# A change to a kernel

A Trainium2 kernel in Tile for eight cores. Each change is traced through the code before it is run; then its result is given, and at the end why.

## The reference

~~~python
import numpy as np
import jax
import jax.numpy as jnp
def _softmax(x, axis=-1):
    return jax.nn.softmax(x, axis=axis)
def _gelu(x):
    return jax.nn.gelu(x, approximate=True)
def _silu(x):
    return jax.nn.silu(x)
def _sigmoid(x):
    return jax.nn.sigmoid(x)
def _layernorm(x, axis=-1, eps=1e-05):
    m = jnp.mean(x, axis=axis, keepdims=True)
    v = jnp.var(x, axis=axis, keepdims=True)
    return (x - m) / jnp.sqrt(v + eps)
def _scatter_add(tgt, idx, src, axis=0):
    return tgt.at[idx].add(src)
def _segment_sum(src, seg, n):
    return jax.ops.segment_sum(src, seg, n)
kernel_name = 'mk_adj_resnorm_d2_adj_r2_4374d4'
def setup_float32(seed: int=0):
    np.random.seed(seed)
    _w = jnp.asarray
    def _rec_inputs():
        import jax
        import jax.numpy as jnp
        _gk = jax.random.key(0)
        x = 7.22e-05 + 1 * jax.random.normal(jax.random.fold_in(_gk, 1), (1354, 512), jnp.float32)
        _a = jax.random.bernoulli(jax.random.fold_in(_gk, 2), 0.0118168, (1354, 1354))
        _a = jnp.logical_or(_a, jnp.eye(1354, dtype=bool))
        _af = _a.astype(jnp.float32)
        _af = _af * jax.random.uniform(jax.random.fold_in(_gk, 3), (1354, 1354), jnp.float32, 0.05, 1)
        adj = _af
        return (x, adj)
    x, adj = _rec_inputs()
    def _L0_gnn_setup():
        import jax, jax.numpy as jnp
        import numpy as np
        N = 4096
        IN_FEATURES = 512
        OUT_FEATURES = 512
        key = jax.random.key(0)
        k_x, k_adj, k_w, k_b = jax.random.split(key, 4)
        x = jax.random.normal(k_x, (N, IN_FEATURES), dtype=jnp.float32)
        adj = jax.random.uniform(k_adj, (N, N), dtype=jnp.float32)
        stdv = 1.0 / np.sqrt(OUT_FEATURES)
        weight = jax.random.uniform(k_w, (IN_FEATURES, OUT_FEATURES), dtype=jnp.float32, minval=-stdv, maxval=stdv)
        bias = jax.random.uniform(k_b, (OUT_FEATURES,), dtype=jnp.float32, minval=-stdv, maxval=stdv)
        return {'x': x, 'adj': adj, 'weight': weight, 'bias': bias}
    _L0_gnn_all = _L0_gnn_setup()
    _L0_gnn_in = {k: v for k, v in _L0_gnn_all.items() if k in ('weight', 'bias')}
    del _L0_gnn_all
    def _L1_gnn_setup():
        import jax, jax.numpy as jnp
        import numpy as np
        N = 4096
        D = 512
        def adjacent_mat(adj):
            adj = adj + jnp.eye(adj.shape[0], dtype=adj.dtype)
            deg = jnp.sum(adj, axis=1)
            dinv = jnp.where(deg > 0, deg ** (-0.5), 0.0).astype(adj.dtype)
            return dinv[:, None] * adj * dinv[None, :]
        key = jax.random.key(0)
        k1, k2 = jax.random.split(key)
        x = jax.random.normal(k1, (N, D), dtype=jnp.float32)
        Coefficient2 = 1e-08 * jnp.ones((N, N), dtype=jnp.float32)
        A = jax.random.uniform(k2, (N, N), dtype=jnp.float32)
        return {'x': x, 'Coefficient2': Coefficient2, 'A': A}
    _L1_gnn_all = _L1_gnn_setup()
    _L1_gnn_in = {k: v for k, v in _L1_gnn_all.items() if k in ()}
    del _L1_gnn_all
    return {'x': x, 'adj': adj, 'L0_gnn_weight': _L0_gnn_in['weight'], 'L0_gnn_bias': _L0_gnn_in['bias']}
def reference_float32(x, adj, L0_gnn_weight, L0_gnn_bias):
    import jax
    import jax.numpy as jnp
    def _L0_gnn_ref(x, adj, weight, bias):
        import jax, jax.numpy as jnp
        import numpy as np
        N = 4096
        IN_FEATURES = 512
        OUT_FEATURES = 512
        support = jnp.matmul(x, weight)
        output = jnp.matmul(adj, support)
        return output + bias
    def _L1_gnn_ref(x, Coefficient2, A):
        import jax, jax.numpy as jnp
        import numpy as np
        N = 4096
        D = 512
        def adjacent_mat(adj):
            adj = adj + jnp.eye(adj.shape[0], dtype=adj.dtype)
            deg = jnp.sum(adj, axis=1)
            dinv = jnp.where(deg > 0, deg ** (-0.5), 0.0).astype(adj.dtype)
            return dinv[:, None] * adj * dinv[None, :]
        A_c = jax.lax.stop_gradient(A)
        adj = adjacent_mat((A_c + A_c.T) * 0.5)
        y = Coefficient2 @ adj
        y = y @ x
        return y
    x = _layernorm(x + _L0_gnn_ref(x, adj, L0_gnn_weight, L0_gnn_bias), axis=-1)
    x = _layernorm(x + _L1_gnn_ref(x, adj, adj), axis=-1)
    return x
_drawn_inputs = setup_float32
def setup_float32(seed=0):
    import zlib
    import numpy as np
    out = dict(_drawn_inputs(seed))
    spreads = {}
    factors = {}
    for name, (base, spread) in spreads.items():
        noise = np.random.default_rng([zlib.crc32(name.encode()), seed]).standard_normal(out[name].shape)
        drawn = base * np.exp(spread * noise) if base else spread * noise
        out[name] = jnp.asarray(drawn.astype(out[name].dtype))
    for name, factor in factors.items():
        out[name] = (out[name] * factor).astype(out[name].dtype)
    return out
def setup_inputs():
    return {k: jnp.asarray(v).astype(jnp.bfloat16) for k, v in setup_float32(0).items()}
def reference(**inputs):
    out = reference_float32(**{k: v.astype(jnp.float32) for k, v in inputs.items()})
    return jax.tree.map(lambda v: v.astype(jnp.bfloat16), out)
~~~

## The kernel

This version passes the check below.

~~~python
from concourse import mybir
import concourse.bass as bass
from concourse.masks import make_identity
from concourse.libnrt import PhysicalAddress, get_dma_mask_from_physical, logical_to_physical_core_id
ACT = mybir.ActivationFunctionType
ALU = mybir.AluOpType
AX = mybir.AxisListType
N = 1354
D = 512
H = 256
L = 171
ST = 169
MT = [(0, 128), (128, 43)]
KN = [128] * 10 + [88]
CH = [slice(0, H), slice(H, D)]
QW = 128
CQ = [slice(QW * c, QW * c + QW) for c in range(4)]
def input_shard_spec():
    return {}
def kernel(tc, ins, outs):
    nc = tc.nc
    bf = mybir.dt.bfloat16
    f32 = mybir.dt.float32
    A, x, W, b = ins["adj"], ins["x"], ins["L0_gnn_weight"], ins["L0_gnn_bias"]
    out = outs[0]
    G = [list(range(8))]
    def dram(h, off, dims):
        return bass.AP(tensor=h[:, :].tensor, offset=off, ap=[list(d) for d in dims])
    def sub(t, off, dims):
        a = t[:]
        return bass.AP(tensor=a.tensor, offset=a.offset + off, ap=[list(a.ap[0])] + [list(d) for d in dims])
    with (
        tc.sbuf_pool(name="sb", bufs=1) as sb,
        tc.psum_pool(name="ps", bufs=1) as ps,
    ):
        def pt_bank():
            return ps.tile([128, 512], f32, name="pt", bufs=2)
        def pu_bank():
            return ps.tile([128, 512], f32, name="pu", bufs=6)
        def pair(nm, dt, w=D):
            return [sb.tile([m, w], dt, name=f"{nm}{i}") for i, (_, m) in enumerate(MT)]
        arow = [sb.tile([128, N], bf, name=f"arow{i}") for i in range(2)]
        xrow1 = sb.tile([128, D], bf, name="xrow1")
        xm = sb.tile([128, 8, D], bf, name="xm")
        xt = sb.tile([128, 2, D], bf, name="xt")
        xz = sb.tile([128, D], bf, name="xz")
        acol = sb.tile([128, 10, L], bf, name="acol")
        acolz = sb.tile([88, L], bf, name="acolz")
        ws = [sb.tile([128, 2, D], bf, name=f"ws{j}") for j in range(2)]
        e0 = sb.tile([128, 128], bf, name="e0")
        pad = sb.tile([88, 7], f32, name="pad")
        mkz = sb.tile([88, 1], f32, name="mkz")
        mask = mkz[:]
        cm = sb.tile([128, 8], f32, name="cm")
        ones = sb.tile([128, 128], bf, name="ones")
        epst = sb.tile([128, 1], f32, name="epst")
        warm = sb.tile([128, 1], f32, name="warm")
        ident = sb.tile([128, 128], bf, name="ident")
        idt = sb.tile([128, 129], bf, name="idt")
        id1 = sb.tile([128, 44], bf, name="id1")
        idb = sb.tile([128, 43], bf, name="idb")
        arp = [sb.tile([128, 3, 128], bf, name=f"arp{i}") for i in range(2)]
        art = sb.tile([128, 10, L], bf, name="art")
        artz = sb.tile([88, L], bf, name="artz")
        asum = sb.tile([128, 10, L], bf, name="asum")
        asumz = sb.tile([88, L], bf, name="asumz")
        ut = sb.tile([128, 4, L], bf, name="ut")
        one_f = sb.tile([128, 1], f32, name="one_f")
        csum = sb.tile([128, 11, 2], f32, name="csum")
        junk = sb.tile([43, N], bf, name="junk")
        rsum = sb.tile([128, 2], f32, name="rsum")
        cpx = sb.tile([128, 8, 2], f32, name="cpx")
        cpy = sb.tile([43, 8, 2], f32, name="cpy")
        dd = sb.tile([128, 2], f32, name="dd")
        dg = sb.tile([128, 2], f32, name="dg")
        dinv = sb.tile([128, 2], f32, name="dinv")
        pen = sb.tile([128, 2], f32, name="pen")
        dhalf = sb.tile([128, 2], f32, name="dhalf")
        x1 = [sb.tile([128, D], bf, name=f"x1{i}") for i in range(2)]
        zr = pair("zr", bf)
        zd = pair("zd", f32)
        tr = pair("tr", bf)
        orow = pair("or", bf)
        Z, T = [[[sb.tile([128, 8, QW], bf, name=f"{nm}m{c}") for c in range(4)],
                 [sb.tile([128, 2, H], bf, name=f"{nm}t{h}") for h in range(2)],
                 [sb.tile([88, H], bf, name=f"{nm}z{h}") for h in range(2)]] for nm in "zt"]
        o0 = [sb.tile([128, 8, H], bf, name=f"o0{k}") for k in range(2)]
        o1 = sb.tile([43, 8, D], bf, name="o1")
        shared = [t[:] for fam in (Z, T) for ts in fam for t in ts] + [o0[0][:], o0[1][:], o1[:], cpx[:], cpy[:]]
        with (
            tc.collective(replica_groups=G, shared_outs=shared, sems=18) as cc,
            tc.manual_schedule(),
        ):
            xv = x[:1352, :].rearrange("(r l) f -> l r f", r=8)
            nc.scalar.dma_start(out=xm[:, 0:2, :], in_=xv[0:128, 0:2, :])
            pid = nc.sync.partition_id()
            pid_pe = nc.tensor.partition_id()
            pid_act = nc.scalar.partition_id()
            nc.vector.memset(ones[:], 1.0)
            nc.vector.memset(arow[1][:], 0.0)
            nc.vector.memset(epst[:], 1e-5)
            nc.vector.memset(xrow1[:], 0.0)
            nc.vector.memset(xz[64:], 0.0)
            nc.sync.dma_start(out=arow[0][:, 0:680], in_=A[bass.ds(pid * ST, 128), 0:680])
            nc.scalar.dma_start(out=arow[1][:43], in_=A[bass.ds(pid_act * ST + 128, 43), :])
            nc.sync.dma_start(out=arow[0][:, 680:N], in_=A[bass.ds(pid * ST, 128), 680:N])
            nc.sync.dma_start(out=xm[:, 2:5, :], in_=xv[0:128, 2:5, :])
            nc.sync.dma_start(out=xm[:, 5:8, :], in_=xv[0:128, 5:8, :])
            nc.sync.dma_start(out=xt[:].rearrange("p k f -> p (k f)"), in_=dram(x, 128 * D, [[ST * D, 8], [2 * D, 16], [1, 2 * D]]))
            nc.sync.dma_start(out=xz[:88], in_=dram(x, 160 * D, [[ST * D, 8], [D, 11], [1, D]]))
            nc.sync.dma_start(out=xz[96:97], in_=b[:].unsqueeze(0))
            for j in range(2):
                nc.sync.dma_start(out=ws[j][:], in_=W[256 * j:256 * j + 256, :].rearrange("(k p) f -> p k f", p=128))
            nc.sync.dma_start(out=xrow1[:43], in_=x[bass.ds(pid * ST + 128, 43), :])
            nc.vector.memset(one_f[:], 1.0)
            nc.vector.memset(e0[:], 0.0)
            nc.vector.memset(e0[96:97], 1.0)
            nc.vector.memset(rsum[:], 0.0)
            nc.vector.memset(dd[:], 0.0)
            nc.scalar.activation(warm[:], epst[:], ACT.Sqrt)
            make_identity(nc, ident[:])
            nc.gpsimd.memset(pad[:], 1.0)
            nc.gpsimd.affine_select(out=pad[:], in_=pad[:], compare_op=ALU.is_ge, fill=0.0, base=-9, pattern=[[-11, 7]], channel_multiplier=1)
            nc.gpsimd.affine_select(out=pad[:], in_=pad[:], compare_op=ALU.is_ge, fill=0.0, base=10, pattern=[[11, 7]], channel_multiplier=-1)
            nc.vector.tensor_reduce(mkz[:], pad[:], axis=AX.X, op=ALU.add)
            nc.vector.memset(cm[:], 0.0)
            nc.vector.memset(cm[:41], 1.0)
            nc.vector.memset(cm[:43, 7:8], 1.0)
            nc.vector.tensor_scalar(mkz[:], mkz[:], -1.0, 1.0, op0=ALU.mult, op1=ALU.add)
            nc.vector.tensor_copy(idt[:, 0:1], ones[:, 0:1])
            nc.vector.tensor_copy(idt[:, 1:129], ident[:])
            nc.vector.tensor_copy(id1[:, 0:43], ident[:, 0:43])
            nc.vector.tensor_copy(idb[:], ident[:, 0:43])
            nc.gpsimd.memset(x1[1][:], 0.0)
            def AT(q):
                return art[:, q, :] if q < 10 else artz[:]
            def AS(q):
                return asum[:, q, :] if q < 10 else asumz[:]
            def kt(fam, c, q):
                if q < 8:
                    return fam[0][c][:, q, :]
                w = slice(c % 2 * QW, c % 2 * QW + QW)
                return fam[1][c // 2][:, q - 8, w] if q < 10 else fam[2][c // 2][:, w]
            class Stage:
                def __init__(self, mat, fam, nm, own, bank):
                    self.mat, self.fam, self.bank, self.own = mat, fam, bank, own
                    self.sa = [sb.tile([128, 2, 128], bf, name=f"sa{nm}{h}") for h in range(2)]
                    for t in self.sa:
                        nc.gpsimd.memset(t[:], 0.0)
                    self.pms, self.pas = {}, {}
                def out(self, c):
                    return self.pms[c][:, 0:QW]
                def main(self, c, qs):
                    if c not in self.pms:
                        self.pms[c] = pu_bank()
                    for q in qs:
                        nc.tensor.matmul(self.out(c), lhsT=self.mat(q)[:, 0:128], rhs=kt(self.fam, c, q), start=(q == 0), stop=(q == 10))
                def own_main(self, c):
                    nc.tensor.matmul(self.out(c), lhsT=ident[:], rhs=self.own[0][:, CQ[c]], start=False, stop=False)
                def tail(self, c, qs=range(11)):
                    h, g = divmod(c, 2)
                    if h not in self.pas:
                        self.pas[h] = self.bank()
                    p = self.pas[h][:, 64 * g:64 * g + 43]
                    for q in qs:
                        nc.tensor.matmul(p, lhsT=kt(self.fam, c, q), rhs=self.mat(q)[:, 128:L], start=(g == 0 and q == 0), stop=(q == 10), skip_group_check=True)
                def tail_out(self, h, copy):
                    copy(self.sa[h][:, :, 0:43], self.pas[h][:, 0:128].rearrange("p (g c) -> p g c", g=2)[:, :, 0:43])
                def back(self, h):
                    p = pu_bank()[:, 0:H]
                    for g in range(2):
                        if self.own is not None:
                            nc.tensor.matmul(p[:, CQ[g]], lhsT=ident[:], rhs=self.own[1][:, CQ[2 * h + g]], start=True, stop=False)
                        nc.tensor.matmul(p[:, CQ[g]], lhsT=self.sa[h][:, g, :], rhs=ident[:], start=(self.own is None), stop=True)
                    return p[:43]
            K8, KR = list(range(8)), [8, 9, 10]
            s2 = Stage(AS, Z, "t", None, pu_bank)
            s3 = Stage(AT, T, "y", x1, pt_bank)
            def spin(n, w=None):
                r = ones[:] if w is None else w
                pw = pu_bank()[:, 0:QW]
                for _ in range(n):
                    nc.tensor.matmul(pw, lhsT=ones[:], rhs=r, start=True, stop=True)
            spin(18)
            def arT_in(i, q):
                return arow[i][:, ST * q:ST * q + 128] if q < 8 else arp[i][:, q - 8, :KN[q]]
            def perm(i):
                nc.vector.tensor_copy(arp[i][:, 0:2, :].rearrange("p q (r s) -> p q r s", r=8), sub(arow[i], 128, [[1, 2], [ST, 8], [2, 16]]))
                nc.vector.tensor_copy(arp[i][:, 2, 0:88].rearrange("p (r s) -> p r s", r=8), sub(arow[i], 160, [[ST, 8], [1, 11]]))
            nc.scalar.copy(id1[:, 43:44], cm[:, bass.ds(pid_act, 1)])
            def tr_mm(i, q, k, pt):
                m = 129 if i == 0 else 44
                p = pt[:, 256 * k + 129 * i:256 * k + 129 * i + m]
                nc.tensor.matmul(p[:KN[q]], lhsT=arT_in(i, q), rhs=(idt if i == 0 else id1)[:], start=True, stop=True)
            def tr_out(n, qs, pt):
                if qs == (10,):
                    nc.vector.tensor_scalar(artz[:], pt[:88, 1:172], mask, None, op0=ALU.mult)
                    nc.vector.tensor_copy(csum[:88, 10, :], bass.AP(tensor=pt[:88].tensor, offset=pt[:88].offset, ap=[list(pt[:88].ap[0]), [172, 2]]))
                    return
                src = pt[:].rearrange("p (k f) -> p k f", k=2)[:, :, 1:172]
                cs = sub(pt, 0, [[256, 2], [172, 2]])
                if n % 2 == 0:
                    nc.scalar.copy(art[:, qs[0]:qs[0] + 2, :], src)
                    nc.scalar.copy(csum[:, qs[0]:qs[0] + 2, :], cs)
                else:
                    nc.vector.tensor_copy(art[:, qs[0]:qs[0] + 2, :], src)
                    nc.vector.tensor_copy(csum[:, qs[0]:qs[0] + 2, :], cs)
            tps = [((q, q + 1), pu_bank() if q < 6 else pt_bank()) for q in (0, 2, 4, 6, 8)] + [((10,), pu_bank())]
            for grp_ in (tps[:2], tps[2:4]):
                for i in range(2):
                    for qs, pt in grp_:
                        for k, q in enumerate(qs):
                            tr_mm(i, q, k, pt)
                for qs, pt in grp_:
                    tr_out(qs[0] // 2, qs, pt)
                if grp_[0][0][0] == 0:
                    perm(1)
                    perm(0)
            def xk(q, ft):
                c = slice(ft * 128, ft * 128 + 128)
                if q < 8:
                    return xm[:, q, c]
                return xt[:, q - 8, c] if q < 10 else xz[:88, c]
            def u_part(q):
                for ft in range(4):
                    nc.tensor.matmul(pu[ft][:, :L], lhsT=xk(q, ft), rhs=AT(q), start=(q == 0), stop=False)
            pu = [pu_bank() for _ in range(4)]
            for q in range(3):
                u_part(q)
            for n, (qs, pt) in enumerate(tps[4:]):
                for k, q in enumerate(qs):
                    for i in range(2):
                        tr_mm(i, q, k, pt)
                tr_out(n, qs, pt)
            nc.vector.tensor_reduce(rsum[:, 0:1], arow[0][:], axis=AX.X, op=ALU.add)
            nc.scalar.activation(junk[:], arow[1][:43], ACT.Copy, accum_out=rsum[:43, 1:2])
            cc.remote_dma_broadcast_einops(cpx[:], csum[:, 0:8, :], remote_sem=cc.sems[12], rearrange="R p S f -> S p R f")
            cc.remote_dma_broadcast_einops(cpy[0:32], csum[:, 8:10, :], remote_sem=cc.sems[12], rearrange="R (S s) q f -> S (s q) R f", sizes={"s": 16})
            cc.remote_dma_broadcast_einops(cpy[32:43], csum[:88, 10, :], remote_sem=cc.sems[12], rearrange="R (S s) f -> S s R f", sizes={"s": 11})
            nc.gpsimd.memset(acol[0:1, 0, 0:1], 0.0)
            nc.gpsimd.memset(acol[0:1, 4, 0:1], 0.0)
            nc.gpsimd.memset(acol[0:1, 8, 0:1], 0.0)
            av = A[:1352, :].rearrange("(r l) f -> l r f", r=8)
            for k in (0, 4):
                nc.sync.dma_start(out=acol[:, k:k + 4, :], in_=av[0:128, k:k + 4, bass.ds(pid * ST, L)])
            for k in range(2):
                nc.sync.dma_start(out=acol[:, 8 + k, :], in_=bass.AP(tensor=A[:, :].tensor, offset=A[128 + k:129 + k, bass.ds(pid * ST, L)].offset, ap=[[ST * N, 8], [2 * N, 16], [1, L]]))
            nc.sync.dma_start(out=acolz[:], in_=bass.AP(tensor=A[:, :].tensor, offset=A[160:161, bass.ds(pid * ST, L)].offset, ap=[[ST * N, 8], [N, 11], [1, L]]))
            for q in range(3, 8):
                u_part(q)
            for ft in range(4):
                for q in range(8, 11):
                    nc.tensor.matmul(pu[ft][:, :L], lhsT=xk(q, ft), rhs=AT(q), start=False, stop=(q == 10))
                if ft % 2:
                    nc.scalar.copy(ut[:, ft, :], pu[ft][:, :L])
                else:
                    nc.vector.tensor_copy(ut[:, ft, :], pu[ft][:, :L])
            cc.wait_inc(cc.sems[12], 48, acquire=[cpx[:], cpy[:]])
            nc.vector.tensor_reduce(dd[:, 0:1], cpx[:], axis=AX.XY, op=ALU.add)
            nc.vector.tensor_reduce(dd[:43, 1:2], cpy[:], axis=AX.XY, op=ALU.add)
            nc.vector.tensor_tensor(dd[:], dd[:], rsum[:], op=ALU.add)
            nc.vector.tensor_scalar(dd[:], dd[:], 0.5, 1.0, op0=ALU.mult, op1=ALU.add)
            nc.vector.tensor_scalar(pen[:], dd[:], 0.0, 1e36, op0=ALU.is_le, op1=ALU.mult)
            nc.vector.tensor_scalar(dg[:], dd[:], 6e-8, None, op0=ALU.max)
            nc.scalar.activation(dinv[:], dg[:], ACT.Sqrt)
            hq = [pt_bank(), pt_bank(), pu_bank()]
            hb = pu_bank()
            hh = [[(hq[0][:, 0:H], CH[0]), (hq[1][:, 0:QW], CQ[2]), (hq[2][:, 0:QW], CQ[3])],
                  [(hb[:43, CH[k]], CH[k]) for k in range(2)]]
            def h_pre(p, i, o, m, c):
                if i:
                    nc.tensor.matmul(p, lhsT=idb[:], rhs=xrow1[:, c], start=True, stop=False)
                    nc.tensor.matmul(p, lhsT=e0[:, :m], rhs=xz[:, c], start=False, stop=False)
                    return
                nc.tensor.matmul(p, lhsT=e0[:], rhs=xz[:, c], start=True, stop=False)
                nc.tensor.matmul(p, lhsT=ident[:], rhs=xm[:, bass.ds(pid_pe, 1), c].rearrange("p a f -> p (a f)"), start=False, stop=False)
            def h_main(p, i, o, m, c, fts=range(4)):
                for ft in fts:
                    nc.tensor.matmul(p, lhsT=ut[:, ft, o:o + m], rhs=ws[ft // 2][:, ft % 2, c], start=False, stop=(ft == 3))
            hg = [(p, i, o, m, c) for i, (o, m) in enumerate(MT) for p, c in hh[i]]
            h_pre(*hg[0])
            h_main(*hg[0], fts=(0, 1))
            for g in hg[1:3]:
                h_pre(*g)
                h_main(*g, fts=(0, 1))
            for g in hg[:3]:
                h_main(*g, fts=(2, 3))
            for g in hg[3:]:
                h_pre(*g)
                h_main(*g)
            st = [sb.tile([m, 3 - i, 6], f32, name=f"sta{i}") for i, (_, m) in enumerate(MT)]
            mv = [sb.tile([m, 2], f32, name=f"mva{i}") for i, (_, m) in enumerate(MT)]
            rs, nb, rd, nd = [[sb.tile([m, 1], f32, name=f"{nm}a{i}") for i, (_, m) in enumerate(MT)] for nm in ("rs", "nb", "rd", "nd")]
            def sq(i):
                m = MT[i][1]
                nc.vector.bn_aggr(mv[i][:], st[i][:])
                nc.scalar.activation(rd[i][:], mv[i][:, 1:2], ACT.Sqrt, bias=pen[:m, i:i + 1], scale=dg[:m, i:i + 1])
                nc.scalar.activation(rs[i][:], mv[i][:, 1:2], ACT.Sqrt, bias=epst[:m])
            def zscale(i):
                m = MT[i][1]
                nc.vector.reciprocal(rd[i][:], rd[i][:])
                w = QW if i == 0 else H
                nc.vector.tensor_scalar(zr[i][:m, 0:w], hh[i][0][0][:, 0:w], mv[i][:, 0:1], rd[i][:], op0=ALU.subtract, op1=ALU.mult)
                nc.vector.scalar_tensor_tensor(nd[i][:], mv[i][:, 0:1], -1.0, rd[i][:], op0=ALU.mult, op1=ALU.mult)
                if i == 0:
                    nc.scalar.activation(zr[i][:m, w:H], hh[i][0][0][:, w:H], ACT.Identity, bias=nd[i][:], scale=rd[i][:])
                for p, c in hh[i][1:]:
                    nc.scalar.activation(zr[i][:m, c], p, ACT.Identity, bias=nd[i][:], scale=rd[i][:])
            def asum_q(e, q, n=2):
                e.tensor_tensor(asum[:, q:q + n, :], art[:, q:q + n, :], acol[:, q:q + n, :], op=ALU.add)
            def x1_scale(i):
                nc.vector.reciprocal(rs[i][:], rs[i][:])
                yield
                nc.vector.scalar_tensor_tensor(nb[i][:], mv[i][:, 0:1], -1.0, rs[i][:], op0=ALU.mult, op1=ALU.mult)
                yield
            nc.vector.bn_stats(st[0][:, 0, :], hh[0][0][0])
            for k in range(1, 3):
                nc.vector.bn_stats(st[0][:, k, :], hh[0][k][0])
            nc.vector.scalar_tensor_tensor(pen[:], dg[:], 1e-5, pen[:], op0=ALU.mult, op1=ALU.add)
            sq(0)
            asum_q(nc.vector, 0)
            asum_q(nc.vector, 2)
            zscale(0)
            for k in range(2):
                nc.vector.bn_stats(st[1][:, k, :], hh[1][k][0])
            nc.vector.reciprocal(dinv[:], dinv[:])
            sq(1)
            nc.vector.scalar_tensor_tensor(dinv[:], dd[:], 0.0, dinv[:], op0=ALU.is_gt, op1=ALU.mult)
            asum_q(nc.vector, 4)
            asum_q(nc.vector, 8)
            zscale(1)
            xs = [x1_scale(i) for i in range(2)]
            next(xs[1])
            next(xs[0])
            next(xs[1])
            nc.vector.scalar_tensor_tensor(asumz[:], acolz[:], mask, artz[:], op0=ALU.mult, op1=ALU.add)
            nc.vector.tensor_scalar(dhalf[:], dinv[:], 0.5, None, op0=ALU.mult)
            next(xs[0])
            def send_main(src, fam, c, sem):
                cc.remote_dma_broadcast_einops(fam[0][c][:], src[0][:, CQ[c]], remote_sem=sem, repeat="R p f -> S p R f")
            def send_tail(src, fam, h, sem):
                cc.remote_dma_broadcast_einops(fam[1][h][:], src[1][0:32, CH[h]], remote_sem=sem, repeat="R (s q) f -> S (R s) q f", sizes={"s": 16})
                cc.remote_dma_broadcast_einops(fam[2][h][:], src[1][32:43, CH[h]], remote_sem=sem, repeat="R s f -> S (R s) f")
            def sends(src, fam, sems, order):
                for kind, c in order:
                    if kind == "m":
                        send_main(src, fam, c, sems[c])
                    else:
                        send_tail(src, fam, c, sems[4 + c])
            def waits(fam, sems):
                for c in range(4):
                    cc.wait_inc(sems[c], 16, acquire=[fam[0][c][:]])
                for h in range(2):
                    cc.wait_inc(sems[4 + h], 32, acquire=[fam[1][h][:], fam[2][h][:]])
            asum_q(nc.gpsimd, 6, 1)
            sends(zr, Z, cc.sems[0:6], (("m", 0), ("m", 1), ("m", 2)))
            asum_q(nc.gpsimd, 7, 1)
            sends(zr, Z, cc.sems[0:6], (("t", 0), ("m", 3), ("t", 1)))
            waits(Z, cc.sems[0:6])
            spin(20, xm[:, 0, 0:QW])
            def x1_out(i, ks):
                for k in ks:
                    p, c = hh[i][k]
                    nc.scalar.activation(x1[i][:MT[i][1], c], p, ACT.Identity, bias=nb[i][:], scale=rs[i][:])
            def t_main(c):
                nc.vector.scalar_tensor_tensor(tr[0][:, CQ[c]], s2.out(c), dhalf[:, 0:1], zd[0][:, CQ[c]], op0=ALU.mult, op1=ALU.add)
            def t_tail(h):
                nc.vector.scalar_tensor_tensor(tr[1][:, CH[h]], s2.back(h), dhalf[:43, 1:2], zd[1][:, CH[h]], op0=ALU.mult, op1=ALU.add)
            for i, (o, m) in enumerate(MT):
                nc.scalar.activation(zd[i][:], zr[i][:], ACT.Copy, scale=dinv[:m, i:i + 1])
            for c in range(2):
                s2.main(c, K8)
                s2.tail(c, K8)
            for _ in range(2):
                pu_bank()
            s2.main(2, K8)
            for c in range(2):
                s2.main(c, KR)
                t_main(c)
            for c in range(2):
                s2.tail(c, KR)
            s2.tail_out(0, nc.scalar.copy)
            x1_out(0, (2,))
            x1_out(1, (0, 1))
            x1_out(0, (0, 1))
            s2.main(3, K8)
            for c in range(2, 4):
                s2.main(c, KR)
                t_main(c)
            t_tail(0)
            s2.tail(2)
            s2.tail(3)
            s2.tail_out(1, nc.scalar.copy)
            stb = [sb.tile([m, n, 6], f32, name=f"stb{i}") for i, m, n in ((0, 128, 4), (1, 43, 2))]
            sends(tr, T, cc.sems[6:12], (("m", 0), ("m", 1), ("m", 2), ("m", 3), ("t", 0)))
            cc.wait_inc(cc.sems[6], 16, acquire=[T[0][0][:]])
            s3.main(0, K8)
            cc.wait_inc(cc.sems[7], 16, acquire=[T[0][1][:]])
            s3.main(1, K8[:3])
            t_tail(1)
            sends(tr, T, cc.sems[6:12], (("t", 1),))
            for c in range(2, 4):
                cc.wait_inc(cc.sems[6 + c], 16, acquire=[T[0][c][:]])
            for h in range(2):
                cc.wait_inc(cc.sems[10 + h], 32, acquire=[T[1][h][:], T[2][h][:]])
            def fin0(c):
                nc.vector.bn_stats(stb[0][:, c, :], s3.out(c))
            s3.main(1, K8[3:])
            s3.main(2, K8)
            for c in range(3):
                s3.own_main(c)
            s3.main(3, K8)
            s3.own_main(3)
            for c in range(4):
                s3.main(c, KR)
                fin0(c)
            for c in range(4):
                s3.tail(c)
            mv0, mv1 = [sb.tile([m, 2], f32, name=f"mvb{m}") for _, m in MT]
            r0, r1 = [sb.tile([m, 1], f32, name=f"rsb{m}") for _, m in MT]
            n0, n1 = [sb.tile([m, 1], f32, name=f"nbb{m}") for _, m in MT]
            def scales(mv, r, n):
                nc.vector.reciprocal(r[:], r[:])
                nc.vector.scalar_tensor_tensor(n[:], mv[:, 0:1], -1.0, r[:], op0=ALU.mult, op1=ALU.mult)
            nc.vector.bn_aggr(mv0[:], stb[0][:])
            nc.scalar.activation(r0[:], mv0[:, 1:2], ACT.Sqrt, bias=epst[:])
            s3.tail_out(0, nc.vector.tensor_copy)
            s3.tail_out(1, nc.scalar.copy)
            scales(mv0, r0, n0)
            for c in range(4):
                if c % 2:
                    nc.scalar.activation(orow[0][:, CQ[c]], s3.out(c), ACT.Identity, bias=n0[:], scale=r0[:])
                else:
                    nc.vector.tensor_scalar(orow[0][:, CQ[c]], s3.out(c), r0[:], n0[:], op0=ALU.mult, op1=ALU.add)
            p1 = []
            for h in range(2):
                p1.append(s3.back(h))
                if h == 0:
                    pu_bank()
            for h in range(2):
                nc.vector.bn_stats(stb[1][:, h, :], p1[h])
            nc.vector.bn_aggr(mv1[:], stb[1][:])
            nc.scalar.activation(r1[:], mv1[:, 1:2], ACT.Sqrt, bias=epst[:43])
            scales(mv1, r1, n1)
            nc.scalar.activation(orow[1][:, CH[0]], p1[0], ACT.Identity, bias=n1[:], scale=r1[:])
            nc.vector.tensor_scalar(orow[1][:, CH[1]], p1[1], r1[:], n1[:], op0=ALU.mult, op1=ALU.add)
            def to_rank0(src, dst, sems):
                for arm in tc.SwitchCoreId([mybir.EngineType.Pool]):
                    rank = arm.logical % 8
                    base = arm.logical - rank
                    phys = [logical_to_physical_core_id(base % 128 + r, arm.node_id_4, trn_type="TRN2") for r in range(8)]
                    masks = [get_dma_mask_from_physical(p, phys[0]) for p in phys]
                    pa = PhysicalAddress.from_phys(phys[0], node_id=arm.node_id_4)
                    if rank:
                        for s_, d_, sem in zip(src, dst, sems):
                            n_ = 41 if d_.shape[0] == 43 and rank < 7 else d_.shape[0]
                            cc.remote_dma(d_[0:n_, rank, :], s_[0:n_], remote_sem=sem, pid=pa.pnc, routing_id=pa.rid, dma_engine_mask=masks[rank])
                    else:
                        for d_, sem in zip(dst, sems):
                            cc.wait_inc(sem, sum(bin(k).count("1") for k in masks[1:]), acquire=[d_])
            ov = out[:1352, :].rearrange("(r l) f -> l r f", r=8)
            with tc.If(pid == 0):
                nc.sync.dma_start(out=out[0:128, :], in_=orow[0][:])
            rows = [slice(0, 48), slice(48, 128)]
            to_rank0([orow[0][r, c] for c in CH for r in rows], [o0[k][r] for k in range(2) for r in rows], cc.sems[13:17])
            for k, c in enumerate(CH):
                for j, r in enumerate(rows):
                    with tc.If(pid == 0):
                        nc.sync.dma_start(out=ov[r, 1:8, c], in_=o0[k][r, 1:8, :])
            to_rank0([orow[1][:]], [o1[:]], cc.sems[17:18])
            with tc.If(pid == 0):
                nc.sync.dma_start(out=ov[128:169, 1:8], in_=o1[:41, 1:8])
                nc.sync.dma_start(out=out[1352:1354, :], in_=o1[41:43, 7, :])
                nc.sync.dma_start(out=out[128:169, :], in_=orow[1][:41])
~~~

## The check

Each version is built for the chip and then run in the instruction-level simulator with its race detector on. The run must end, and the outputs must be finite and agree with the reference within bounds. A version can fail by a data race, a semaphore race, a deadlock, NaN or inf, wrong values, a read of memory that it has not written, or a refusal by the build. The simulator fills memory that was never written with NaN and refuses most reads of bytes that still belong to an earlier tile. Tile gives a tile its slot at its first write; tiles of one tag take their slots in the order in which the code first writes them, while other ready work may be reordered; a deadlock over slots is found when the kernel is built. The race detector takes semaphore waits and drains, with what follows from them, as order. Queue order serves between TensorE's matmuls and transposes, except in the row-tile case below; on another engine it does not order a compute instruction's write after an earlier compute instruction's read, whatever the distance. It also counts as data races, when nothing orders them, two engines on one PSUM bank and 32-partition quadrant, reads included; two matmuls from different row tiles of one tiling mode into one bank and quadrant; and two Pool instructions in which different Q7 cores both read or both write the same 16 partitions, the cores being counted from each operand's start partition. A wait on an engine's compute instruction covers its earlier compute instructions. Most reads of SBUF or PSUM bytes last written under another tensor's name are refused, padding included.

## Change 1, to the kernel above

~~~diff
--- before.py
+++ after.py
@@ -92,22 +92,22 @@
             tc.manual_schedule(),
         ):
             xv = x[:1352, :].rearrange("(r l) f -> l r f", r=8)
+            nc.vector.memset(ones[:], 1.0)
+            nc.vector.memset(xz[64:], 0.0)
             nc.scalar.dma_start(out=xm[:, 0:2, :], in_=xv[0:128, 0:2, :])
+            nc.scalar.dma_start(out=xz[:88], in_=dram(x, 160 * D, [[ST * D, 8], [D, 11], [1, D]]))
             pid = nc.sync.partition_id()
             pid_pe = nc.tensor.partition_id()
             pid_act = nc.scalar.partition_id()
-            nc.vector.memset(ones[:], 1.0)
             nc.vector.memset(arow[1][:], 0.0)
             nc.vector.memset(epst[:], 1e-5)
             nc.vector.memset(xrow1[:], 0.0)
-            nc.vector.memset(xz[64:], 0.0)
             nc.sync.dma_start(out=arow[0][:, 0:680], in_=A[bass.ds(pid * ST, 128), 0:680])
             nc.scalar.dma_start(out=arow[1][:43], in_=A[bass.ds(pid_act * ST + 128, 43), :])
             nc.sync.dma_start(out=arow[0][:, 680:N], in_=A[bass.ds(pid * ST, 128), 680:N])
-            nc.sync.dma_start(out=xm[:, 2:5, :], in_=xv[0:128, 2:5, :])
-            nc.sync.dma_start(out=xm[:, 5:8, :], in_=xv[0:128, 5:8, :])
+            for k in (2, 4, 6):
+                nc.sync.dma_start(out=xm[:, k:k + 2, :], in_=xv[0:128, k:k + 2, :])
             nc.sync.dma_start(out=xt[:].rearrange("p k f -> p (k f)"), in_=dram(x, 128 * D, [[ST * D, 8], [2 * D, 16], [1, 2 * D]]))
-            nc.sync.dma_start(out=xz[:88], in_=dram(x, 160 * D, [[ST * D, 8], [D, 11], [1, D]]))
             nc.sync.dma_start(out=xz[96:97], in_=b[:].unsqueeze(0))
             for j in range(2):
                 nc.sync.dma_start(out=ws[j][:], in_=W[256 * j:256 * j + 256, :].rearrange("(k p) f -> p k f", p=128))
@@ -260,9 +260,6 @@
             nc.vector.tensor_reduce(dd[:43, 1:2], cpy[:], axis=AX.XY, op=ALU.add)
             nc.vector.tensor_tensor(dd[:], dd[:], rsum[:], op=ALU.add)
             nc.vector.tensor_scalar(dd[:], dd[:], 0.5, 1.0, op0=ALU.mult, op1=ALU.add)
-            nc.vector.tensor_scalar(pen[:], dd[:], 0.0, 1e36, op0=ALU.is_le, op1=ALU.mult)
-            nc.vector.tensor_scalar(dg[:], dd[:], 6e-8, None, op0=ALU.max)
-            nc.scalar.activation(dinv[:], dg[:], ACT.Sqrt)
             hq = [pt_bank(), pt_bank(), pu_bank()]
             hb = pu_bank()
             hh = [[(hq[0][:, 0:H], CH[0]), (hq[1][:, 0:QW], CQ[2]), (hq[2][:, 0:QW], CQ[3])],
@@ -280,11 +277,11 @@
             hg = [(p, i, o, m, c) for i, (o, m) in enumerate(MT) for p, c in hh[i]]
             h_pre(*hg[0])
             h_main(*hg[0], fts=(0, 1))
-            for g in hg[1:3]:
-                h_pre(*g)
-                h_main(*g, fts=(0, 1))
-            for g in hg[:3]:
-                h_main(*g, fts=(2, 3))
+            h_pre(*hg[1])
+            h_pre(*hg[2])
+            h_main(*hg[0], fts=(2, 3))
+            h_main(*hg[1])
+            h_main(*hg[2])
             for g in hg[3:]:
                 h_pre(*g)
                 h_main(*g)
@@ -314,6 +311,9 @@
                 nc.vector.scalar_tensor_tensor(nb[i][:], mv[i][:, 0:1], -1.0, rs[i][:], op0=ALU.mult, op1=ALU.mult)
                 yield
             nc.vector.bn_stats(st[0][:, 0, :], hh[0][0][0])
+            nc.vector.tensor_scalar(pen[:], dd[:], 0.0, 1e36, op0=ALU.is_le, op1=ALU.mult)
+            nc.vector.tensor_scalar(dg[:], dd[:], 6e-8, None, op0=ALU.max)
+            nc.scalar.activation(dinv[:], dg[:], ACT.Sqrt)
             for k in range(1, 3):
                 nc.vector.bn_stats(st[0][:, k, :], hh[0][k][0])
             nc.vector.scalar_tensor_tensor(pen[:], dg[:], 1e-5, pen[:], op0=ALU.mult, op1=ALU.add)
~~~

### Trace

1. The diff, hunk by hunk.
 - Opening block: `memset(ones)` and `memset(xz[64:])` move ahead of the first DMA. The load of `xz[:88]` moves from the sync queue, behind `xt`, to the scalar queue, behind `xm[:, 0:2]`.
 - Same block: the two loads `xm[:, 2:5]` and `xm[:, 5:8]` become a loop over k = 2, 4, 6 with width 2.
 - After the `dd` arithmetic: the writes of `pen`, `dg` and `dinv` leave. All three are [128, 2] f32 in SBUF.
 - The h matmuls: the order over `hg[0]`, `hg[1]`, `hg[2]` changes. It touches `hq[0]` and `hq[1]` (tag `pt`) and `hq[2]` (tag `pu`).
 - After the first `bn_stats`: the three lines for `pen`, `dg`, `dinv` arrive.

2. Does anything now read `ones` or `xz` before it is written? `ones` is first read by `tensor_copy(idt[:, 0:1], ones[:, 0:1])` and by `spin(18)`, both far below the memset.
 - Three writers touch `xz`: the memset of partitions 64 to 127, the load of 0 to 87, and the bias row `xz[96:97]`.
 - The load overlaps the memset on partitions 64 to 87, so the load must come second. In code order it does, `nc.vector.memset(xz[64:], 0.0)` standing two lines above it.
 - The write-after-write between the Vector engine and the scalar DMA queue is an overlap of one tile, which Tile tracks and turns into a wait. The other order would put zeros over rows 64 to 87.
 - The bias row overlaps the memset only, not the load (96 is outside 0 to 87). It stays after the memset, on sync, and gets its own wait.

3. Do the two `xz` DMAs, now on different queues, race? The Trainium skill says DMAs are not ordered by queue or engine, only by the completion semaphore. Their destinations are partitions 0 to 87 and 96, with no common byte, so no order is needed between them.
 - The readers are `xz[:88, c]` in `xk` for q = 10, and `xz[:, c]` in `h_pre`. The latter takes all 128 partitions.
 - Rows 88 to 95 and 97 to 127 are memset zeros, row 96 is the bias, and `e0` selects row 96. Every byte is written, under the name `xz`, and TensorE must wait on memset and both loads.

4. Is the moved load legal on the scalar queue? It is a plain bf16 to bf16 copy, DRAM to SBUF, with no cast or transpose, so HWDGE from ACT takes it.
 - The source dims are 8, 11 and 512, giving 88 rows of 512. The destination is 88 by 512. The last dim is contiguous: at one run per row there are 88 runs in all, nowhere near the limit of 65,535 per engine.
 - The largest element is r = 7, s = 10: row 160 + 7·169 + 10 = 1353, the last row of `x`. It stays in bounds.

5. Can the earlier wait hold ACT in a cycle? ACT issues `xm[:, 0:2]`, then waits for the second Vector memset. That memset depends on nothing, and it precedes every Vector instruction that could need ACT. No cycle can form here. `pid_act` is read afterwards and first used by the `arow[1]` load, which still follows it.

6. Does the `xm` loop cover the tile? k = 2 gives 2:4, k = 4 gives 4:6, k = 6 gives 6:8, and with 0:2 from scalar all eight blocks are present once.
 - Source `xv[0:128, k:k + 2, :]` has the same shape, [128, 2, 512], as the destination.
 - `xm[:, bass.ds(pid_pe, 1), c]` has a runtime index and so depends on all four loads. By then `u_part(0)` to `u_part(7)` have read every block on the same engine.

7. The h groups in their new order. `hg[0]` is `hq[0][:, 0:256]` for columns 0 to 255, `hg[1]` is `hq[1][:, 0:128]`, and `hg[2]` is `hq[2][:, 0:128]`. The PE sequence is: pre 0, main 0 (ft 0, 1), pre 1, pre 2, main 0 (ft 2, 3), main 1 (ft 0 to 3), main 2 (ft 0 to 3).
 - Does a `start=True` clear another open group? Groups 0, 1 and 2 are open together, and the Trainium skill says `first_mm` clears the bits of a whole bank on the quadrants written. The three tiles are [128, 512] f32, 2 KiB each, hence three separate banks. The starts of pre 1 and pre 2 leave group 0's bits alone.
 - Does each group still get every term once? Group 0 gets ft 0, 1, 2, 3 with stop at 3. Groups 1 and 2 use the default `fts=range(4)` and stop at 3. The bias and identity terms come once each from `h_pre`, so the sums keep the same terms.
 - Groups 3 and 4 share `hb`, but run pre and main one after the other. Group 3 is finished when group 4's start clears the bits, and its data stays. That part is unaltered.

8. Slots. Is the order of first writes still the order that the code asks for, without a stall? For `pt`, `hq[0]` comes first and then `hq[1]`. They need the banks of the tps tiles for q = 6 and q = 8, which `tr_out` empties long before.
 - For `pu` the first writes are spin, tps 0, tps 2, tps 4, then the four `pu[ft]`, tps 10, `hq[2]`, `hb`. `hq[2]` is the tenth with six slots, so four earlier tiles must be free.
 - Spin and the tps tiles for 0, 2, 4 have all been evacuated before `u_part` is finished, and none of that evacuation waits on h work. `hb` needs a fifth, tps 10, emptied by `tr_out`. That `tr_out` stands before `cc.wait_inc(cc.sems[12], ...)`.
 - The earlier write of `hq[2]` therefore finds a slot.

9. Is anything read before the moved `pen`, `dg`, `dinv` lines? Between the old and new places stand the PE work, tile declarations, definitions of `sq`, `zscale`, `asum_q`, `x1_scale`, and one `bn_stats`. Definitions run nothing.
 - The first reads come later. The update `pen = dg * 1e-5 + pen` follows the two `bn_stats` of the k loop. `sq(0)` reads `pen` and `dg`, and `reciprocal(dinv[:], dinv[:])` comes after `zscale(0)`.
 - `dd` itself is not rewritten in the interval, so the values are the same. Columns and rows are fully covered: `dd` was memset to 0.0 and then filled, so row 43 onward of column 1 is finite.

10. Does the move set up a cycle between ACT and Vector? Vector now does `bn_stats` on `hq[0]`, then `pen`, `dg`; ACT does `Sqrt(dg)`. `bn_stats` needs PE's main 0, which needs `ut`, and ACT's copies into `ut` stand earlier on its queue than the Sqrt. PE waits on nothing that follows the Sqrt. The chain runs forward only.
 - Could that `bn_stats` collide in PSUM? It reads `hq[0]`'s bank after group 0's stop, while PE writes the banks of `hq[1]`, `hq[2]` and `hb`. The same bank is not touched by two engines.
 - The in-place update of `pen`, and `dg` feeding a following op as an operand, are same-engine dependencies. The Trainium skill warns that DRAIN does not make these safe, but Tile tracks them by tile access and emits the waits, also for the ACT read of `dg`.

11. Weighing. Semaphores, remote sends and their counts are untouched, no SBUF tile is added, and the numeric terms are identical. The riskiest new access is the scalar-queue load into `xz[:88]` over the freshly memset rows 64 to 87. It is closed by `nc.vector.memset(xz[64:], 0.0)` being written before it, so that the tracked overlap orders the two. Next comes the early `h_pre(*hg[2])`, closed by `hq = [pt_bank(), pt_bank(), pu_bank()]` giving three separate banks. No fault stands, and the version is expected to pass.

Verdict before the run: it passes the check (chance of passing: 94 in 100).

### Result

The version passed the check.

## Why change 1 passed

A near version gave wrong values:

~~~text
AssertionError: relative error 1.105804e-01 > 2e-2
assert 0.11058043882132322 < 0.02
~~~

From that version to this one:

~~~diff
--- before.py
+++ after.py
@@ -93,4 +93,6 @@
         ):
             xv = x[:1352, :].rearrange("(r l) f -> l r f", r=8)
+            nc.vector.memset(ones[:], 1.0)
+            nc.vector.memset(xz[64:], 0.0)
             nc.scalar.dma_start(out=xm[:, 0:2, :], in_=xv[0:128, 0:2, :])
             nc.scalar.dma_start(out=xz[:88], in_=dram(x, 160 * D, [[ST * D, 8], [D, 11], [1, D]]))
@@ -98,6 +100,4 @@
             pid_pe = nc.tensor.partition_id()
             pid_act = nc.scalar.partition_id()
-            nc.vector.memset(ones[:], 1.0)
-            nc.vector.memset(xz[64:], 0.0)
             nc.vector.memset(arow[1][:], 0.0)
             nc.vector.memset(epst[:], 1e-5)
~~~

The place that could most easily have broken is `xz`. The scalar-queue load of `xz[:88]` now stands near the top, and `nc.vector.memset(xz[64:], 0.0)` covers partitions 64 to 127, so the two share partitions 64 to 87. Whichever is written later in the code wins, because Tile keeps the order of two overlapping writes to one tile. In this version the memset stands above the load, so the 24 shared rows end with data from `x`.

The near version has the same load, but its memset comes after the `pid_act` line, below the load. Tile then orders the zeros last, with no race to report. Partitions 64 to 87 hold r = 5 with s = 9 and 10, and all 11 rows of r = 6 and r = 7. `xk(10, ft)` feeds them as zeros, so `pu` loses 20 of the 1354 source rows; the other four partitions, s = 9 and 10 of r = 5 and r = 6, hold duplicates of the next shard's rows, which `mask` already zeroes in `artz`. That fits the message `relative error 1.105804e-01 > 2e-2`: finite and wrong. The bias row `xz[96:97]` follows the memset in both versions and survives.

The rule is Tile's tracking of write-after-write in code order; the run shows its effect.

The moved `pen`, `dg`, `dinv` lines still precede their first readers, and the reordered h groups sit in three separate banks.

On a chip. No chip run of this version is shown, and a pass in the simulator leaves that open.

The trace in hindsight. Step 2 decided it: it named the overlap on partitions 64 to 87 and said that the other order "would put zeros over rows 64 to 87". The near version's run bears that out.

Step 8 has a false phrase: "Spin and the tps tiles for 0, 2, 4 have all been evacuated". Nothing ever reads the spin bank; it is freed once its 18 matmuls are done. The slot count stands: `hq[2]` is the tenth `pu` tile of six slots, and the four before it that must be free are spin and tps 0, 2, 4.

The pass settles the Vector/ACT chain of step 10 for the simulator only. No step rested on left-out lines.

To carry over. When a DMA load is moved ahead of other setup, check every memset that overlaps its destination: the memset must stand before the load in the code, since Tile will faithfully order a later memset over the loaded rows without any error.
